# A change to a kernel

A Trainium2 kernel in raw Bass. Each change is traced through the code before it is run; then its result is given, and at the end why.

## The inputs

From the reference program:

~~~python
kernel_name = 'mk_xattn_ffn_d1_seqx_r8_46d296'
~~~

The reference program's inputs, by name, type and shape:

~~~text
x: float32 [4, 256, 128]
ctx_1024: float32 [4, 1601, 128]
L0_xattn_Wq: float32 [128, 128]
L0_xattn_bq: float32 [128]
L0_xattn_Wk: float32 [128, 128]
L0_xattn_bk: float32 [128]
L0_xattn_Wv: float32 [128, 128]
L0_xattn_bv: float32 [128]
L0_ffn_router_weight: float32 [8, 128]
L0_ffn_router_bias: float32 [8]
L0_ffn_gate_up_proj: float32 [8, 128, 512]
L0_ffn_gate_up_bias: float32 [8, 512]
L0_ffn_down_proj: float32 [8, 256, 128]
L0_ffn_down_bias: float32 [8, 128]
~~~

## The kernel

This version passes the check below. Parts that the changes do not touch are left out, as marked.

~~~python
import numpy as np
import concourse.bass as bass
from concourse import mybir
from contextlib import ExitStack
F32 = mybir.dt.float32
F32R = mybir.dt.float32r
ALU = mybir.AluOpType
ACT = mybir.ActivationFunctionType
AX = mybir.AxisListType
BATCHES, QUERIES, DIM = 4, 256, 128
KEYS = 1601
EXPERTS, HIDDEN, TOP_K = 8, 256, 2
P = 128
TILES = BATCHES * QUERIES // P
TPB = QUERIES // P
KT_FULL = KEYS // P
KT = KT_FULL + 1
K_REST = KEYS - KT_FULL * P
KEYS_EVEN = KEYS + KEYS % 2
SCALE = float(1.0 / np.sqrt(DIM).astype(np.float32))
CLIP = 100.0
EPS = 1e-5
ALPHA, LIMIT = 1.702, 7.0
E_BASE = float(np.float32(np.e))
_CW = KEYS // 4 // 2 * 2
SCORE_CHUNKS = [(c * _CW, _CW, _CW) for c in range(3)] + [(3 * _CW, KEYS - 3 * _CW, KEYS_EVEN - 3 * _CW)]
NCH = len(SCORE_CHUNKS)
PREP = [(0, 2), (2, 3), (5, 3)]
CTX_GROUPS = [(t, min(4, KT - t)) for t in range(0, KT, 4)]
PT_GROUPS = [(t, min(2, KT - t)) for t in range(0, KT, 2)]
CTX_FIRST = 4
PAIRS = EXPERTS // 2
WARM_UP = 10
HALF = TILES // 2
HTOK = HALF * P
STEPS = 2 * EXPERTS
PAIR_STEPS = [(0, 0), (1, 0), (0, 1), (1, 1)]
def _transpose_bank_uses():
    order = [("ctx", 0, g) for g in range(len(CTX_GROUPS))]
    for b in range(BATCHES + 1):
        for ctx_part, pt_part in (((0, 1), (0, 1, 2, 3)), ((2, 3), (4, 5, 6))):
            order += [("ctx", b + 1, g) for g in ctx_part if b + 1 < BATCHES]
            order += [("pt", b - 1, g) for g in pt_part if b >= 1]
    seen, found = [0, 0], {}
    for kind, b, g in order:
        found[kind, b, g] = (g % 2, seen[g % 2])
        seen[g % 2] += 1
    return found, seen
T_USE, T_TOTAL = _transpose_bank_uses()
def build(nc, x, ctx_in, att_w, more_w, rows, gu, dn, db, out):
    es = ExitStack()
    with es:
        def sb(name, shape, dt=F32):
            return es.enter_context(nc.sbuf_tensor(name, shape, dt))
        def sem(name):
            return es.enter_context(nc.semaphore(name))
        x_sb = sb("x_sb", [P, TILES, DIM])
        ctx_sb = [sb(f"ctx_sb{b}", [P, KT, DIM]) for b in range(BATCHES)]
        att_sb = sb("att_sb", [P, 2 * DIM + 2])
        wq_sb, wkT_sb, bqk_sb = att_sb[:, 0:DIM], att_sb[:, DIM:2 * DIM], att_sb[:, 2 * DIM:2 * DIM + 2]
        more_sb = sb("more_sb", [P, DIM + EXPERTS + EXPERTS * 4])
        wv_sb, wr_sb, gub_sb = more_sb[:, 0:DIM], more_sb[:, DIM:DIM + EXPERTS], more_sb[:, DIM + EXPERTS:]
        rows_sb = sb("rows_sb", [P, DIM + EXPERTS])
        bv_sb, rb_sb = rows_sb[:, 0:DIM], rows_sb[:, DIM:DIM + EXPERTS]
        bqs_sb = sb("bqs_sb", [P, 1])
        gu_sb = sb("gu_sb", [P, EXPERTS * 2 * HIDDEN])
        gub1_sb = sb("gub1_sb", [P, EXPERTS * 4])
        dn_sb = sb("dn_sb", [P, EXPERTS * 2 * DIM])
        db_sb = sb("db_sb", [EXPERTS, DIM])
        ident = sb("ident", [P, P])
        before = sb("before", [P, EXPERTS, EXPERTS])
# ... lines 72 to 78 left out
        shift = sb("shift", [P, TILES])
        xn = sb("xn", [P, TILES, DIM])
        stats2 = sb("stats2", [P, TILES, 6])
        mv2 = sb("mv2", [P, TILES, 2])
        ve2 = sb("ve2", [P, TILES])
        rstd2 = sb("rstd2", [P, TILES])
        xn2 = sb("xn2", [P, TILES, DIM])
        xT = sb("xT", [P, TILES * P])
        qT = sb("qT", [P, TILES * P])
        g_hi = sb("g_hi", [P, TILES * P], F32R)
        g_lo = sb("g_lo", [P, TILES * P], F32R)
        clip_hi = sb("clip_hi", [P, TILES])
        row_max = sb("row_max", [P, TILES, NCH + 1])
        neg_max = sb("neg_max", [P, TILES])
        row_sum = sb("row_sum", [P, TILES])
        inv_sum = sb("inv_sum", [P, TILES])
        ct_hi = [sb(f"ct_hi{i}", [P, KEYS_EVEN], F32R) for i in range(2)]
        ct_lo = [sb(f"ct_lo{i}", [P, KEYS_EVEN], F32R) for i in range(2)]
        sc = sb("sc", [P, TPB, KEYS_EVEN])
        pr = sb("pr", [P, 2, TPB, KEYS_EVEN])
        pT = sb("pT", [P, KT, TPB * P])
        oT = sb("oT", [P, TPB * P])
        xb = sb("xb", [P, TILES, DIM])
        x1 = sb("x1", [P, TILES, DIM])
        x2_hi = sb("x2_hi", [P, TILES * P], F32R)
        x2_lo = sb("x2_lo", [P, TILES * P], F32R)
# ... lines 105 to 107 left out
        lmax = sb("lmax", [P, TILES])
        ex = sb("ex", [P, TILES, EXPERTS])
        esum = sb("esum", [P, TILES])
        esum_inv = sb("esum_inv", [P, TILES])
        prob = sb("prob", [P, TILES, EXPERTS])
        beats = sb("beats", [P, HALF * EXPERTS, EXPERTS])
        ties = sb("ties", [P, HALF * EXPERTS, EXPERTS])
        rank = sb("rank", [P, TILES, EXPERTS])
        w_route = sb("w_route", [P, TILES, EXPERTS])
        w_scaled = sb("w_scaled", [P, TILES * EXPERTS])
        wT = sb("wT", [EXPERTS, TILES * P])
        w_hi = [sb(f"w_hi{i}", [P, 2 * HIDDEN], F32R) for i in range(2)]
        w_lo = [sb(f"w_lo{i}", [P, 2 * HIDDEN], F32R) for i in range(2)]
        gate = sb("gate", [P, 2, 2, HTOK])
        up = sb("up", [P, 2, 2, HTOK])
        act_t = [old[:].rearrange("p (c t) -> p c t", c=2) for old in (xT, qT)]
        y_sb = xn2[:].rearrange("p (k t) d -> p k (t d)", k=2)
        out_sb = xn
        S = [es.enter_context(nc.psum_tensor(f"S{i}", [P, 512], F32)) for i in range(4)]
        T = [es.enter_context(nc.psum_tensor(f"T{i}", [P, 512], F32)) for i in range(2)]
        O = es.enter_context(nc.psum_tensor("O", [P, 512], F32))
        M = es.enter_context(nc.psum_tensor("M", [P, 512], F32))
        BIAS = (O, M)
        bq_scaled = sem("bq_scaled")
        x0_in, x1_in, att_in, more_in = sem("x0_in"), sem("x1_in"), sem("att_in"), sem("more_in")
        ctx_in_s = [sem(f"ctx_in{b}") for b in range(BATCHES)]
        ctx_first_in = sem("ctx_first_in")
        rows_in, db_in, gu_in, dn_in, out_done = sem("rows_in"), sem("db_in"), sem("gu_in"), sem("dn_in"), sem("out_done")
        const_ready = sem("const_ready")
        pad_ready = sem("pad_ready")
        blank_ready = sem("blank_ready")
        var_ready, rstd_ready, xn_ready = sem("var_ready"), sem("rstd_ready"), sem("xn_ready")
        shift_ready = sem("shift_ready")
        stats2_ready, mv2_ready = sem("stats2_ready"), sem("mv2_ready")
        var2_ready, rstd2_ready, xn2_ready = sem("var2_ready"), sem("rstd2_ready"), sem("xn2_ready")
        xT_done, xT_copied, q_done, q_copied = sem("xT_done"), sem("xT_copied"), sem("q_done"), sem("q_copied")
        g_done, g_hi_ready, g_lo_ready = sem("g_done"), sem("g_hi_ready"), sem("g_lo_ready")
        t_done, t_free = [sem("t_done0"), sem("t_done1")], [sem("t_free0"), sem("t_free1")]
        ct_hi_ready = sem("ct_hi_ready")
        s_done, s_free = sem("s_done"), sem("s_free")
        negmax_ready, clipped, p_ready = sem("negmax_ready"), sem("clipped"), sem("p_ready")
        o_done, oT_copied, v_done, x1_ready = sem("o_done"), sem("oT_copied"), sem("v_done"), sem("x1_ready")
        xb_ready, inv_ready = sem("xb_ready"), sem("inv_ready")
        x2_done, x2_hi_ready, x2_lo_ready = sem("x2_done"), sem("x2_hi_ready"), sem("x2_lo_ready")
        r_done, logit_ready, ldiff_ready, exp_ready = sem("r_done"), sem("logit_ready"), sem("ldiff_ready"), sem("exp_ready")
        lmax_ready, esum_ready, esum_inv_ready = sem("lmax_ready"), sem("esum_ready"), sem("esum_inv_ready")
        prob_ready, beats_ready, route_ready = sem("prob_ready"), sem("beats_ready"), sem("route_ready")
        chain = sem("chain")
        w_ready = sem("w_ready")
        w_hi_ready = sem("w_hi_ready")
        gub1_ready = sem("gub1_ready")
        gu_done, gate_copied, up_copied = sem("gu_done"), sem("gate_copied"), sem("up_copied")
        silu_ready, up_clipped, act_ready = sem("silu_ready"), sem("up_clipped"), sem("act_ready")
        y_done, y_scaled, y_added = sem("y_done"), sem("y_scaled"), sem("y_added")
# ... lines 162 to 164 left out
        block = es.enter_context(nc.Block())
        x_v = x.rearrange("b (t p) d -> p (b t) d", p=P)
        out_v = out.rearrange("b (t p) d -> p (b t) d", p=P)
        SETUP_CONSTS = 6
        @block.sync
        def _(sp):
            sp.dma_start(x_sb[:, 0:TPB], x_v[:, 0:TPB]).then_inc(x0_in, 16)
            sp.dma_start(x_sb[:, TPB:TILES], x_v[:, TPB:TILES]).then_inc(x1_in, 16)
            for b in range(BATCHES):
                full = ctx_in[b, 0:KT_FULL * P, :].rearrange("(p t) d -> p t d", t=KT_FULL)
                if b == 0:
                    sp.dma_start(ctx_sb[b][:, 0:CTX_FIRST, :], full[:, 0:CTX_FIRST, :]).then_inc(ctx_first_in, 16)
                    full = full[:, CTX_FIRST:, :]
                sp.dma_start(ctx_sb[b][:, KT_FULL - full.shape[1]:KT_FULL, :], full).then_inc(ctx_in_s[b], 16)
                sp.dma_start(ctx_sb[b][0:K_REST, KT_FULL, :], ctx_in[b, KT_FULL * P:KEYS, :]).then_inc(ctx_in_s[b], 16)
                if b == 0:
                    sp.dma_start(rows_sb[:], rows.partition_broadcast(P)).then_inc(rows_in, 16)
                    sp.dma_start(more_sb[:], more_w).then_inc(more_in, 16)
            sp.dma_start(gu_sb[:].rearrange("p (e n) -> p e n", e=EXPERTS), gu.rearrange("e h n -> h e n")).then_inc(gu_in, 16)
            sp.dma_start(dn_sb[:].rearrange("p (e c h) -> p e c h", e=EXPERTS, c=2),
                         dn.rearrange("e (c p) h -> p e c h", p=P)).then_inc(dn_in, 16)
            sp.dma_start(db_sb[:], db).then_inc(db_in, 16)
            sp.wait_ge(first_half_ready, 1)
            sp.dma_start(out_v[:, 0:HALF], out_sb[:, 0:HALF]).then_inc(out_done, 16)
            for t in range(HALF, TILES, 2):
                sp.wait_ge(out_ready, t - HALF + 2)
                sp.dma_start(out_v[:, t:t + 2], out_sb[:, t:t + 2]).then_inc(out_done, 16)
            sp.wait_ge(out_done, 48)
        @block.gpsimd
        def _(pool):
            nc.gpsimd.memset(ident[:], 0.0).then_inc(const_ready, 1)
# ... lines 196 to 199 left out
            def inverse_root(dst, src, n, ready, k, then):
                pool.wait_ge(ready, k)
                nc.gpsimd.tensor_tensor(dst, src, minus_half[:, 0:n], ALU.pow).then_inc(then, 1)
            inverse_root(rstd[:, 0:TPB], ve[:, 0:TPB], TPB, var_ready, 1, rstd_ready)
            for j in range(1, len(PREP)):
                t0, n = PREP[j]
                inverse_root(rstd[:, t0:t0 + n], ve[:, t0:t0 + n], n, var_ready, j + 1, rstd_ready)
# ... lines 207 to 214 left out
            pool.wait_ge(rows_in, 16)
            nc.gpsimd.tensor_tensor(xb[:], x_sb[:], bv_sb.unsqueeze(1).to_broadcast([P, TILES, DIM]),
                                    ALU.add).then_inc(xb_ready, 1)
            def router_exponentials(b):
                s = slice(b * TPB, (b + 1) * TPB)
                pool.wait_ge(ldiff_ready, b + 1)
                nc.gpsimd.tensor_tensor(ex[:, s, :], e_base[:].rearrange("p (t e) -> p t e", e=EXPERTS),
                                        logit[:, s, :], ALU.pow).then_inc(exp_ready, 1)
            for b in range(BATCHES):
                s = slice(b * TPB, (b + 1) * TPB)
                inverse_root(rstd2[:, s], ve2[:, s], TPB, var2_ready, b + 1, rstd2_ready)
            for b in range(HALF // TPB, BATCHES):
                router_exponentials(b)
            def add_expert(step, k):
                _, h = PAIR_STEPS[k]
                pool.wait_ge(y_scaled, step + 1)
                acc = x1[:, h * HALF:(h + 1) * HALF, :].rearrange("p t d -> p (t d)")
                if not isinstance(step, int) or step >= 1:
                    pool.wait_ge(y_added, step)
                nc.gpsimd.tensor_tensor(acc, acc, y_sb[:, k % 2, :], ALU.add).then_inc(y_added, 1)
# ... lines 235 to 246 left out
        def _(act):
            act.dma_start(att_sb[:], att_w).then_inc(att_in, 16)
            act.wait_ge(pad_ready, 1)
            nc.scalar.activation(neg_max[:, 0:1], inv_sum[:, 0:1], ACT.Exp)
            def evict_q(j):
                t0, n = PREP[j]
                act.wait_ge(q_done, j + 1)
                act.wait_ge(bq_scaled, 1)
                nc.scalar.activation(qT[:, t0 * P:(t0 + n) * P], M[:, 0:n * P], ACT.Identity, bias=bqs_sb[:],
                                     scale=SCALE).then_inc(q_copied, 1)
            def normalise(j):
                t0, n = PREP[j]
                act.wait_ge(shift_ready, j)
                for t in range(t0, t0 + n):
                    ins = nc.scalar.activation(xn[:, t, :], x_sb[:, t, :], ACT.Identity, bias=shift[:, t:t + 1],
                                               scale=rstd[:, t:t + 1])
                ins.then_inc(xn_ready, 1)
            def copy_xT(j):
                t0, n = PREP[j]
                act.wait_ge(xT_done, j + 1)
                nc.scalar.activation(xT[:, t0 * P:(t0 + n) * P], M[:, 0:n * P], ACT.Copy).then_inc(xT_copied, 1)
            def split_g(j):
                t0, n = PREP[j]
                act.wait_ge(g_done, j + 1)
                nc.scalar.activation(g_hi[:, t0 * P:(t0 + n) * P], M[:, 0:n * P], ACT.Copy).then_inc(g_hi_ready, 1)
            def split_ctx(b, g):
                t0, n = CTX_GROUPS[g]
                bank, before_it = T_USE["ctx", b, g]
                w = min(n * P, KEYS - t0 * P)
                act.wait_ge(t_done[bank], before_it + 1)
                nc.scalar.activation(ct_hi[b % 2][:, t0 * P:t0 * P + w], T[bank][:, 0:w], ACT.Copy).then_inc(ct_hi_ready, 1)
            def exponentials(b, q):
                n = b * TPB + q
                act.wait_ge(clipped, n + 1)
                act.wait_ge(negmax_ready, n + 1)
                nc.scalar.activation(pr[:, b % 2, q, 0:KEYS], sc[:, q, 0:KEYS], ACT.Exp, bias=neg_max[:, n:n + 1],
                                     accum_out=row_sum[:, n:n + 1]).then_inc(p_ready, 1)
            def copy_pT(b, g):
                t0, n = PT_GROUPS[g]
                bank, before_it = T_USE["pt", b, g]
                rows = P if t0 < KT_FULL else K_REST
                act.wait_ge(t_done[bank], before_it + 1)
                nc.scalar.activation(pT[0:rows, t0:t0 + n, :].rearrange("p t q -> p (t q)"), T[bank][0:rows, 0:n * TPB * P],
                                     ACT.Copy).then_inc(t_free[bank], 1)
            def copy_oT(b):
                act.wait_ge(o_done, b + 1)
                nc.scalar.activation(oT[:], O[:, 0:TPB * P], ACT.Copy).then_inc(oT_copied, 1)
            def split_x2(b):
                act.wait_ge(x2_done, b + 1)
                nc.scalar.activation(x2_hi[:, b * QUERIES:(b + 1) * QUERIES], M[:, 0:QUERIES], ACT.Copy).then_inc(x2_hi_ready, 1)
            copy_xT(0)
            split_ctx(0, 0)
# ... lines 299 to 315 left out
            exponentials(0, 1)
            for b in range(1, BATCHES):
                if b + 1 < len(PREP):
                    copy_xT(b + 1)
                for g in range(4):
                    copy_pT(b - 1, g)
                if b + 1 < len(PREP):
                    evict_q(b + 1)
                if b + 1 < BATCHES:
                    split_ctx(b + 1, 2)
                    split_ctx(b + 1, 3)
                if b >= 2:
                    split_x2(b - 2)
                exponentials(b, 0)
                if b + 1 < len(PREP):
                    split_g(b + 1)
                for g in range(4, len(PT_GROUPS)):
                    copy_pT(b - 1, g)
                exponentials(b, 1)
                copy_oT(b - 1)
                if b + 2 < BATCHES:
                    split_ctx(b + 2, 0)
                    split_ctx(b + 2, 1)
            last = BATCHES - 1
            act.wait_ge(ldiff_ready, HALF // TPB)
            nc.scalar.activation(ex[:, 0:HALF, :], logit[:, 0:HALF, :], ACT.Exp).then_inc(exp_ready, 1)
            def ups(step, k, col, ih):
                act.wait_ge(gu_done, step * 4 + 2 * ih + 2)
                if not isinstance(step, int) or step >= 2:
                    act.wait_ge(act_ready, step * 2 - 2)
                nc.scalar.activation(up[:, k % 2, ih, :], S[2 * ih + 1][:], ACT.Identity,
                                     bias=gub1_sb[:, bass.ds(col + 2 + ih, 1)]).then_inc(up_copied, 1)
            def silus(step, k, ih):
                act.wait_ge(gate_copied, step * 2 + ih + 1)
                nc.scalar.activation(gate[:, k % 2, ih, :], gate[:, k % 2, ih, :], ACT.Silu,
                                     scale=ALPHA).then_inc(silu_ready, 1)
            def expert(step, k, col):
                for ih in range(2):
                    ups(step, k, col, ih)
                    silus(step, k, ih)
            def split_w_hi(step, k, e):
                act.wait_ge(gu_done, step * 4 + 4)
                nc.scalar.activation(w_hi[k % 2][:], gu_sb[:, bass.ds(e * (2 * HIDDEN), 2 * HIDDEN)],
                                     ACT.Copy).then_inc(w_hi_ready, 1)
            def copy_wT(h):
                act.wait_ge(wT_done, h + 1)
                nc.scalar.activation(wT[:, h * HTOK:(h + 1) * HTOK], BIAS[h][0:EXPERTS, :], ACT.Copy).then_inc(wT_copied, 1)
            def scale_y(step, k, e):
                _, h = PAIR_STEPS[k]
                act.wait_ge(y_done, step + 1)
                if not isinstance(step, int) or step >= 2:
                    act.wait_ge(y_added, step - 1)
                for t in range(HALF):
                    n = h * HALF + t
                    ins = nc.scalar.activation(y_sb[:, k % 2, t * DIM:(t + 1) * DIM], T[k % 2][:, t * DIM:(t + 1) * DIM],
                                               ACT.Copy, scale=w_scaled[:, bass.ds(e * TILES + n, 1)])
                ins.then_inc(y_scaled, 1)
            for g in range(3):
                copy_pT(last, g)
            act.wait_ge(gub1_ready, 1)
            ups(0, 0, 0, 0)
            copy_pT(last, 3)
# ... lines 378 to 391 left out
            for k in range(4):
                e, h = PAIR_STEPS[k]
                act.wait_ge(route_ready, h + 1)
                scale_y(k, k, e)
                s = k + 2
                e, h = PAIR_STEPS[s % 4]
                expert(s, s % 4, (s // 4 * 2 + e) * 4)
                if h == 1:
                    split_w_hi(s, s, 2 + e)
            with act.Fori(1, PAIRS - 1) as i:
                for k in range(4):
                    scale_y(i * 4 + k, k, i * 2 + PAIR_STEPS[k][0])
# ... lines 404 to 418 left out
        def _(dve):
            links = [0]
            def link(ins):
                links[0] += 1
                ins.then_inc(chain, 1)
                dve.wait_ge(chain, links[0])
            def moments(src, st, m, v, t0, n, then, negated=None):
                for t in range(t0, t0 + n):
                    ins = nc.vector.bn_stats(st[:, t, :], src[:, t, :])
                link(ins)
                for t in range(t0, t0 + n):
                    ins = nc.vector.bn_aggr(m[:, t, :], st[:, t, :])
                link(ins)
                if negated is not None:
                    nc.vector.tensor_scalar(negated[:, t0:t0 + n], m[:, t0:t0 + n, 0], -1.0, None, ALU.mult)
                nc.vector.tensor_scalar(v[:, t0:t0 + n], m[:, t0:t0 + n, 1], EPS, None, ALU.add).then_inc(then, 1)
            def normalise(dst, src, m, r, t0, n, ready, k, then):
                dve.wait_ge(ready, k)
                for t in range(t0, t0 + n):
                    ins = nc.vector.tensor_scalar(dst[:, t, :], src[:, t, :], m[:, t, 0:1], r[:, t:t + 1],
                                                  ALU.subtract, ALU.mult)
                ins.then_inc(then, 1)
            def split_g(j):
                t0, n = PREP[j]
                s = slice(t0 * P, (t0 + n) * P)
                dve.wait_ge(g_hi_ready, j + 1)
                nc.vector.tensor_tensor(g_lo[:, s], M[:, 0:n * P], g_hi[:, s].bitcast(F32), ALU.subtract)
                nc.vector.tensor_scalar(clip_hi[:, t0:t0 + n], M[:, 3 * P:3 * P + n], -1.0, CLIP, ALU.mult, ALU.add)
                nc.vector.tensor_scalar(row_max[:, t0:t0 + n, NCH], M[:, 3 * P:3 * P + n], -1.0, -CLIP,
                                        ALU.mult, ALU.add).then_inc(g_lo_ready, 1)
            def split_ctx(b, g):
                t0, n = CTX_GROUPS[g]
                bank, _ = T_USE["ctx", b, g]
                w = min(n * P, KEYS - t0 * P)
                s = slice(t0 * P, t0 * P + w)
                dve.wait_ge(ct_hi_ready, b * len(CTX_GROUPS) + g + 1)
                nc.vector.tensor_tensor(ct_lo[b % 2][:, s], T[bank][:, 0:w], ct_hi[b % 2][:, s].bitcast(F32),
                                        ALU.subtract).then_inc(t_free[bank], 1)
            def clip_scores(b, q, chunks=range(NCH)):
                n = b * TPB + q
                if chunks[0] == 0:
                    dve.wait_ge(g_lo_ready, prep_of(n) + 1)
                    if b >= 1:
                        dve.wait_ge(p_ready, n - TPB + 1)
                for c in chunks:
                    c0, w, _ = SCORE_CHUNKS[c]
                    dve.wait_ge(s_done, n * NCH + c + 1)
                    nc.vector.tensor_scalar(sc[:, q, c0:c0 + w], S[c][:, 0:w], clip_hi[:, n:n + 1], None, ALU.min, ALU.max,
                                            accum_out=row_max[:, n, c:c + 1]).then_inc(s_free, 1)
            def finish_scores(b, q, between=None):
                n = b * TPB + q
                dve.wait_ge(s_free, (n + 1) * NCH)
                nc.vector.tensor_reduce(neg_max[:, n:n + 1], row_max[:, n, :], AX.X, ALU.max, negate=True).then_inc(negmax_ready, 1)
                if between:
                    between()
                nc.vector.tensor_scalar(sc[:, q, 0:KEYS], sc[:, q, 0:KEYS], row_max[:, n, NCH:NCH + 1], None,
                                        ALU.max).then_inc(clipped, 1)
            def invert_sums(b):
                s = slice(b * TPB, (b + 1) * TPB)
                dve.wait_ge(p_ready, (b + 1) * TPB)
                nc.vector.reciprocal(inv_sum[:, s], row_sum[:, s]).then_inc(inv_ready, 1)
            def residual(b):
                dve.wait_ge(inv_ready, b + 1)
                dve.wait_ge(v_done, b + 1)
                dve.wait_ge(xb_ready, 1)
                for q in range(TPB):
                    n = b * TPB + q
                    ins = nc.vector.scalar_tensor_tensor(x1[:, n, :], O[:, q * DIM:(q + 1) * DIM], inv_sum[:, n:n + 1],
                                                         xb[:, n, :], ALU.mult, ALU.add)
                ins.then_inc(x1_ready, 1)
            def residual_stats(b):
                dve.wait_ge(x1_ready, b + 1)
                for n in range(b * TPB, (b + 1) * TPB):
                    ins = nc.vector.bn_stats(stats2[:, n, :], x1[:, n, :])
                ins.then_inc(stats2_ready, 1)
            def residual_mean(b):
                dve.wait_ge(stats2_ready, b + 1)
                for n in range(b * TPB, (b + 1) * TPB):
                    ins = nc.vector.bn_aggr(mv2[:, n, :], stats2[:, n, :])
                ins.then_inc(mv2_ready, 1)
            def residual_variance(b):
                s = slice(b * TPB, (b + 1) * TPB)
                dve.wait_ge(mv2_ready, b + 1)
                nc.vector.tensor_scalar(ve2[:, s], mv2[:, s, 1], EPS, None, ALU.add).then_inc(var2_ready, 1)
            def residual_moments(b):
                residual_stats(b)
                residual_mean(b)
                residual_variance(b)
            def split_x2(b):
                s = slice(b * QUERIES, (b + 1) * QUERIES)
                dve.wait_ge(x2_hi_ready, b + 1)
                nc.vector.tensor_tensor(x2_lo[:, s], M[:, 0:QUERIES], x2_hi[:, s].bitcast(F32),
                                        ALU.subtract).then_inc(x2_lo_ready, 1)
            def add_router_bias(b):
                s = slice(b * TPB, (b + 1) * TPB)
                dve.wait_ge(r_done, b + 1)
                dve.wait_ge(rows_in, 16)
                nc.vector.tensor_tensor(logit[:, s, :], M[:, 0:TPB * EXPERTS].rearrange("p (t e) -> p t e", e=EXPERTS),
                                        rb_sb.unsqueeze(1).to_broadcast([P, TPB, EXPERTS]), ALU.add).then_inc(logit_ready, 1)
            def logit_maximum(b):
                s = slice(b * TPB, (b + 1) * TPB)
                dve.wait_ge(logit_ready, b + 1)
                nc.vector.tensor_reduce(lmax[:, s], logit[:, s, :], AX.X, ALU.max).then_inc(lmax_ready, 1)
            def logit_differences(b):
                s = slice(b * TPB, (b + 1) * TPB)
                dve.wait_ge(lmax_ready, b + 1)
                nc.vector.tensor_tensor(logit[:, s, :], logit[:, s, :],
                                        lmax[:, s].unsqueeze(2).to_broadcast([P, TPB, EXPERTS]),
                                        ALU.subtract).then_inc(ldiff_ready, 1)
            def half(h):
                return slice(h * HALF, (h + 1) * HALF)
            def sum_exponentials(h):
                s = half(h)
                dve.wait_ge(exp_ready, 1 + 2 * h)
                nc.vector.tensor_reduce(esum[:, s], ex[:, s, :], AX.X, ALU.add).then_inc(esum_ready, 1)
            def invert_exponentials(h):
                s = half(h)
                dve.wait_ge(esum_ready, h + 1)
                nc.vector.reciprocal(esum_inv[:, s], esum[:, s]).then_inc(esum_inv_ready, 1)
            def route_probabilities(h):
                s = half(h)
                dve.wait_ge(esum_inv_ready, h + 1)
                nc.vector.tensor_tensor(prob[:, s, :], ex[:, s, :], esum_inv[:, s].unsqueeze(2).to_broadcast([P, HALF, EXPERTS]),
                                        ALU.mult).then_inc(prob_ready, 1)
            def route_compare(h):
                s = half(h)
                cube = [P, HALF, EXPERTS, EXPERTS]
                b4 = beats[:].rearrange("p (t e) j -> p t e j", e=EXPERTS)
                t4 = ties[:].rearrange("p (t e) j -> p t e j", e=EXPERTS)
                other, own = prob[:, s, :].unsqueeze(2).to_broadcast(cube), prob[:, s, :].unsqueeze(3).to_broadcast(cube)
                dve.wait_ge(const_ready, SETUP_CONSTS)
                dve.wait_ge(prob_ready, h + 1)
                link(nc.vector.tensor_tensor(t4, other, own, ALU.is_equal))
                nc.vector.tensor_tensor(b4, other, own, ALU.is_gt)
                link(nc.vector.tensor_tensor(t4, t4, before[:].unsqueeze(1).to_broadcast(cube), ALU.mult))
                nc.vector.tensor_tensor(beats[:], beats[:], ties[:], ALU.add).then_inc(beats_ready, 1)
            def route_weights(h):
                s = half(h)
                dve.wait_ge(beats_ready, h + 1)
                link(nc.vector.tensor_reduce(rank[:, s, :], beats[:].rearrange("p (t e) j -> p t e j", e=EXPERTS), AX.X, ALU.add))
                link(nc.vector.scalar_tensor_tensor(w_route[:, s, :], rank[:, s, :], float(TOP_K), prob[:, s, :],
                                                    ALU.is_lt, ALU.mult))
                nc.vector.tensor_scalar(w_scaled[:].rearrange("p (e t) -> p t e", t=TILES)[:, s, :], w_route[:, s, :],
                                        1.0 / ALPHA, None, ALU.mult).then_inc(route_ready, 1)
            def split_w_hi(e, buf):
                nc.vector.tensor_copy(w_hi[buf][:], gu_sb[:, bass.ds(e * (2 * HIDDEN), 2 * HIDDEN)]).then_inc(w_hi_ready, 1)
            def split_w_lo(e, buf):
                dve.wait_ge(w_hi_ready, e + 1)
                nc.vector.tensor_tensor(w_lo[buf][:], gu_sb[:, bass.ds(e * (2 * HIDDEN), 2 * HIDDEN)],
                                        w_hi[buf][:].bitcast(F32), ALU.subtract).then_inc(w_ready, 1)
            def prep_of(n):
                return next(j for j, (t0, m) in enumerate(PREP) if t0 <= n < t0 + m)
# ... lines 571 to 640 left out
            def gates(step, k, col, ih):
                dve.wait_ge(gu_done, step * 4 + 2 * ih + 1)
                nc.vector.tensor_scalar(gate[:, k % 2, ih, :], S[2 * ih][:], gub_sb[:, bass.ds(col + ih, 1)], LIMIT,
                                        ALU.add, ALU.min).then_inc(gate_copied, 1)
            def clip_ups(step, k, ih):
                dve.wait_ge(up_copied, step * 2 + ih + 1)
                nc.vector.tensor_scalar(up[:, k % 2, ih, :], up[:, k % 2, ih, :], 1.0 + LIMIT, 1.0 - LIMIT,
                                        ALU.min, ALU.max).then_inc(up_clipped, 1)
            def products(step, k, halves=range(2)):
                for ih in halves:
                    dve.wait_ge(up_clipped, step * 2 + ih + 1)
                    dve.wait_ge(silu_ready, step * 2 + ih + 1)
                    if not isinstance(step, int) or step >= 2:
                        dve.wait_ge(y_done, step - 1)
                    nc.vector.tensor_tensor(act_t[k % 2][:, ih, :], up[:, k % 2, ih, :], gate[:, k % 2, ih, :],
                                            ALU.mult).then_inc(act_ready, 1)
            def expert(step, k, col, split=None):
                for ih in range(2):
                    gates(step, k, col, ih)
                    clip_ups(step, k, ih)
                products(step, k, [0])
                if split is not None:
                    split_w_lo(split, k % 2)
                products(step, k, [1])
# ... lines 665 to 724 left out
            def add_bias(h):
                dve.wait_ge(db_done, h + 1)
                dve.wait_ge(y_added, STEPS - 3)
                s = slice(h * HALF, (h + 1) * HALF)
                nc.vector.tensor_tensor(x1[:, s, :], BIAS[h][:].rearrange("p (t d) -> p t d", d=DIM), x1[:, s, :],
                                        ALU.add).then_inc(bias_added, 1)
            col = i * 8 + 4
# ... lines 732 to 741 left out
            for t in range(HALF):
                n = HALF + t
                w = (EXPERTS - 2) * TILES + n
                nc.vector.scalar_tensor_tensor(x1[:, n, :], T[0][:, t * DIM:(t + 1) * DIM], w_scaled[:, w:w + 1],
                                               x1[:, n, :], ALU.mult, ALU.add).then_inc(y_tile_added, 1)
            for t in range(HALF):
# ... lines 748 to 750 left out
                w = (EXPERTS - 1) * TILES + n
                nc.vector.scalar_tensor_tensor(out_sb[:, n, :], S[t][:, 0:DIM], w_scaled[:, w:w + 1],
                                               x1[:, n, :], ALU.mult, ALU.add).then_inc(out_ready, 1)
        @block.tensor
        def _(pe):
            def three(dst, a_hi, a_lo, b_hi, b_lo):
                nc.tensor.matmul(dst, a_hi, b_hi, start=True, stop=False)
                nc.tensor.matmul(dst, a_hi, b_lo, start=False, stop=False)
                return nc.tensor.matmul(dst, a_lo, b_hi, start=False, stop=True)
            def transpose_xn(j):
                t0, n = PREP[j]
                if j == 0:
                    pe.wait_ge(const_ready, 3)
                else:
                    pe.wait_ge(g_lo_ready, j)
                pe.wait_ge(xn_ready, j + 1)
                for t in range(n):
                    ins = nc.tensor.transpose(M[:, t * P:(t + 1) * P], xn[:, t0 + t, :], ident[:])
                ins.then_inc(xT_done, 1)
            def project_q(j):
                t0, n = PREP[j]
                pe.wait_ge(att_in, 16)
                pe.wait_ge(xT_copied, j + 1)
                nc.tensor.matmul(M[:, 0:n * P], wq_sb, xT[:, t0 * P:(t0 + n) * P], start=True, stop=True).then_inc(q_done, 1)
            def fold_keys(j):
                t0, n = PREP[j]
                pe.wait_ge(q_copied, j + 1)
                nc.tensor.matmul(M[:, 0:n * P], wkT_sb, qT[:, t0 * P:(t0 + n) * P], start=True, stop=True)
                for t in range(n):
                    ins = nc.tensor.matmul(M[:, 3 * P + t:3 * P + t + 1], qT[:, (t0 + t) * P:(t0 + t + 1) * P],
                                           bqk_sb[:, 1:2], start=True, stop=True)
                ins.then_inc(g_done, 1)
            def transpose_ctx(b, g):
                t0, n = CTX_GROUPS[g]
                bank, before_it = T_USE["ctx", b, g]
                if b == 0 and t0 + n <= CTX_FIRST:
                    pe.wait_ge(ctx_first_in, 16)
                else:
                    pe.wait_ge(ctx_in_s[b], 32)
                if before_it:
                    pe.wait_ge(t_free[bank], before_it)
                for t in range(t0, t0 + n):
                    rows = P if t < KT_FULL else K_REST
                    ins = nc.tensor.transpose(T[bank][:, (t - t0) * P:(t - t0) * P + rows], ctx_sb[b][0:rows, t, :],
                                              ident[0:rows, 0:rows])
                ins.then_inc(t_done[bank], 1)
            def scores(b, q, chunks):
                n = b * TPB + q
                tok = slice(n * P, (n + 1) * P)
                if n == 0 and chunks[0] == 0:
                    pe.wait_ge(pad_ready, 1)
                if chunks[0] == 0:
                    pe.wait_ge(g_lo_ready, next(j for j, (t0, m) in enumerate(PREP) if t0 <= n < t0 + m) + 1)
                for c in chunks:
                    c0, _, w = SCORE_CHUNKS[c]
                    if q == 0:
                        bank, before_it = T_USE["ctx", b, (c0 + w - 1) // P // CTX_GROUPS[0][1]]
                        pe.wait_ge(t_free[bank], before_it + 1)
                    if n:
                        pe.wait_ge(s_free, (n - 1) * NCH + c + 1)
                    three(S[c][:, 0:w], g_hi[:, tok], g_lo[:, tok], ct_hi[b % 2][:, c0:c0 + w],
                          ct_lo[b % 2][:, c0:c0 + w]).then_inc(s_done, 1)
            def transpose_p(b, g):
                t0, n = PT_GROUPS[g]
                bank, before_it = T_USE["pt", b, g]
                pe.wait_ge(p_ready, (b + 1) * TPB)
                pe.wait_ge(t_free[bank], before_it)
                for t in range(t0, t0 + n):
                    rows = P if t < KT_FULL else K_REST
                    for q in range(TPB):
                        at = ((t - t0) * TPB + q) * P
                        ins = nc.tensor.transpose(T[bank][0:rows, at:at + P], pr[:, b % 2, q, t * P:t * P + rows], ident[:])
                ins.then_inc(t_done[bank], 1)
            def weighted_sum(b, g):
                t0, n = PT_GROUPS[g]
                bank, before_it = T_USE["pt", b, g]
                pe.wait_ge(t_free[bank], before_it + 1)
                if g == 0 and b:
                    pe.wait_ge(x1_ready, b)
                for t in range(t0, t0 + n):
                    rows = P if t < KT_FULL else K_REST
                    ins = nc.tensor.matmul(O[:, 0:TPB * P], ctx_sb[b][0:rows, t, :], pT[0:rows, t, :],
                                           start=(t == 0), stop=(t == KT - 1))
                if t == KT - 1:
                    ins.then_inc(o_done, 1)
            def project_v(b):
                pe.wait_ge(more_in, 16)
                pe.wait_ge(oT_copied, b + 1)
                for q in range(TPB):
                    ins = nc.tensor.matmul(O[:, q * DIM:(q + 1) * DIM], oT[:, q * P:(q + 1) * P], wv_sb, start=True, stop=True)
                ins.then_inc(v_done, 1)
            def transpose_x2(b):
                pe.wait_ge(xn2_ready, b + 1)
                if b:
                    pe.wait_ge(logit_ready, b)
                for q in range(TPB):
                    ins = nc.tensor.transpose(M[:, q * P:(q + 1) * P], xn2[:, b * TPB + q, :], ident[:])
                ins.then_inc(x2_done, 1)
            def router(b):
                pe.wait_ge(x2_lo_ready, b + 1)
                for q in range(TPB):
                    tok = slice((b * TPB + q) * P, (b * TPB + q + 1) * P)
                    ins = three(M[:, q * EXPERTS:(q + 1) * EXPERTS], x2_hi[:, tok], x2_lo[:, tok], wr_hi[:], wr_lo[:])
                ins.then_inc(r_done, 1)
# ... lines 855 to 864 left out
            def sum_part(b, part):
                for g in range(3) if part == 0 else range(3, len(PT_GROUPS)):
                    if part == 1 and g + 1 < len(PT_GROUPS):
                        transpose_p(b, g + 1)
                    weighted_sum(b, g)
                    if part == 0 and g < 2:
                        transpose_p(b, g + 2)
            scores(0, 0, range(NCH))
            transpose_xn(1)
            transpose_ctx(1, 0)
            transpose_ctx(1, 1)
            project_q(1)
            scores(0, 1, range(NCH))
            transpose_ctx(1, 2)
            transpose_ctx(1, 3)
            fold_keys(1)
            for b in range(1, BATCHES):
                if b + 1 < BATCHES:
                    transpose_ctx(b + 1, 0)
                    transpose_ctx(b + 1, 1)
                scores(b, 0, [0, 1])
                if 2 <= b < BATCHES - 1:
                    project_v(b - 2)
                scores(b, 0, [2])
                if b == BATCHES - 1:
                    project_v(b - 2)
                if b >= 2:
                    transpose_p(b - 1, 0)
                    transpose_p(b - 1, 1)
                scores(b, 0, [3])
                if b + 1 < len(PREP):
                    transpose_xn(b + 1)
                if b == 1:
                    transpose_p(0, 0)
                    transpose_p(0, 1)
                sum_part(b - 1, 0)
                if b + 1 < len(PREP):
                    project_q(b + 1)
                if b + 1 < BATCHES:
# ... lines 904 to 914 left out
            def gate_up(step, k, ih, loads):
# ... lines 916 to 920 left out
                for part in range(2):
                    if isinstance(step, int) and step == 0:
                        if ih == 0 and part == 0:
                            pe.wait_ge(s_free, TILES * NCH)
                    else:
                        pe.wait_ge(up_copied if part else gate_copied, step * 2 + ih - 1)
                    col = slice((part * 2 + ih) * P, (part * 2 + ih + 1) * P)
                    three(S[2 * ih + part][:], w_hi[buf][:, col], w_lo[buf][:, col], x2_hi[:, tok], x2_lo[:, tok]).then_inc(gu_done, 1)
            def down(step, k, e, tiles_apart=False):
# ... lines 930 to 933 left out
                for t in range(HALF):
                    for ih in range(2):
                        if t == 0:
                            pe.wait_ge(act_ready, step * 2 + ih + 1)
                        dst = S[t][:, 0:DIM] if tiles_apart else T[k % 2][:, t * DIM:(t + 1) * DIM]
                        ins = nc.tensor.matmul(dst, act_t[k % 2][:, ih, t * P:(t + 1) * P],
                                               dn_sb[:, bass.ds((e * 2 + ih) * DIM, DIM)], start=(ih == 0), stop=(ih == 1))
                    if tiles_apart:
                        ins.then_inc(y_tile_done, 1)
                if not tiles_apart:
                    ins.then_inc(y_done, 1)
            def transpose_weights(h):
                pe.wait_ge(route_ready, h + 1)
                for t in range(HALF):
                    ins = nc.tensor.transpose(BIAS[h][0:EXPERTS, t * P:(t + 1) * P], w_route[:, h * HALF + t, :], ident[:])
                ins.then_inc(wT_done, 1)
            def routed_bias(h):
                pe.wait_ge(db_in, 16)
                pe.wait_ge(wT_copied, h + 1)
                for t in range(HALF):
                    n = h * HALF + t
                    ins = nc.tensor.matmul(BIAS[h][:, t * DIM:(t + 1) * DIM], wT[:, n * P:(n + 1) * P], db_sb[:],
                                           start=True, stop=True)
                ins.then_inc(db_done, 1)
# ... lines 958 to 968 left out
            gate_up(1, 1, 1, 2)
            pe.wait_ge(x1_ready, BATCHES)
            transpose_weights(0)
            transpose_x2(last)
# ... lines 973 to 987 left out
            i = PAIRS - 1
            pe.wait_ge(logit_ready, BATCHES)
            transpose_weights(1)
            for k in range(4):
                down(i * 4 + k, k, i * 2 + PAIR_STEPS[k][0], tiles_apart=(k == 3))
                s = k + 2
                if s < 4:
                    for ih in range(2):
                        gate_up(i * 4 + s, s, ih, i * 2 + PAIR_STEPS[s][0] + 1)
                if k == 0:
                    routed_bias(1)
def kernel(x, ctx_1024, L0_xattn_Wq, L0_xattn_bq, L0_xattn_Wk, L0_xattn_bk, L0_xattn_Wv, L0_xattn_bv,
           L0_ffn_router_weight, L0_ffn_router_bias, L0_ffn_gate_up_proj, L0_ffn_gate_up_bias,
           L0_ffn_down_proj, L0_ffn_down_bias):
    import concourse.bacc as bacc
    from concourse.bass_utils import run_bass_kernel_spmd
    a = np.ascontiguousarray
    arrays = {
        "in_x": a(x), "in_ctx": a(ctx_1024),
        "in_att_w": a(np.concatenate([L0_xattn_Wq, np.asarray(L0_xattn_Wk).T, np.asarray(L0_xattn_bq)[:, None],
                                      np.asarray(L0_xattn_bk)[:, None]], axis=1)),
        "in_more_w": a(np.concatenate([L0_xattn_Wv, np.asarray(L0_ffn_router_weight).T,
                                       np.asarray(L0_ffn_gate_up_bias).reshape(EXPERTS * 4, P).T], axis=1)),
        "in_rows": a(np.concatenate([L0_xattn_bv, L0_ffn_router_bias])),
        "in_gu": a(L0_ffn_gate_up_proj), "in_dn": a(L0_ffn_down_proj), "in_db": a(L0_ffn_down_bias),
    }
    nc = bacc.Bacc("TRN2", target_bir_lowering=False, num_devices=1)
    args = [nc.dram_tensor(n, v.shape, mybir.dt.from_np(v.dtype), kind="ExternalInput").ap() for n, v in arrays.items()]
    out = nc.dram_tensor("out_x", (BATCHES, QUERIES, DIM), F32, kind="ExternalOutput").ap()
    build(nc, *args, out)
    r = run_bass_kernel_spmd(nc, [arrays], core_ids=[0])
    return r.results[0]["out_x"]
~~~

## The check

Each version is built for the chip and then run in the instruction-level simulator with its race detector on. The run must end, and the outputs must be finite and agree with the reference within bounds. A version can fail by a data race, a semaphore race, a deadlock, NaN or inf, wrong values, a read of memory that it has not written, or a refusal by the build. The simulator fills memory that was never written with NaN and refuses most reads of bytes that still belong to an earlier tile.

## Change 1, to the kernel above

~~~diff
--- before.py
+++ after.py
@@ -29,6 +29,7 @@
 CTX_GROUPS = [(t, min(4, KT - t)) for t in range(0, KT, 4)]
 PT_GROUPS = [(t, min(2, KT - t)) for t in range(0, KT, 2)]
 CTX_FIRST = 4
+KEYS_LOADED = (2, 3)
 PAIRS = EXPERTS // 2
 WARM_UP = 10
 HALF = TILES // 2
@@ -39,7 +40,7 @@
     order = [("ctx", 0, g) for g in range(len(CTX_GROUPS))]
     for b in range(BATCHES + 1):
         for ctx_part, pt_part in (((0, 1), (0, 1, 2, 3)), ((2, 3), (4, 5, 6))):
-            order += [("ctx", b + 1, g) for g in ctx_part if b + 1 < BATCHES]
+            order += [("ctx", b + 1, g) for g in ctx_part if b + 1 < BATCHES and b + 1 not in KEYS_LOADED]
             order += [("pt", b - 1, g) for g in pt_part if b >= 1]
     seen, found = [0, 0], {}
     for kind, b, g in order:
@@ -47,7 +48,7 @@
         seen[g % 2] += 1
     return found, seen
 T_USE, T_TOTAL = _transpose_bank_uses()
-def build(nc, x, ctx_in, att_w, more_w, rows, gu, dn, db, out):
+def build(nc, x, ctx_in, ctxT_in, att_w, more_w, rows, gu, dn, db, out):
     es = ExitStack()
     with es:
         def sb(name, shape, dt=F32):
@@ -120,6 +121,7 @@
         w_lo = [sb(f"w_lo{i}", [P, 2 * HIDDEN], F32R) for i in range(2)]
         gate = sb("gate", [P, 2, 2, HTOK])
         up = sb("up", [P, 2, 2, HTOK])
+        keysT = {b: old[:].rearrange("p k c t -> p (k c t)")[:, 0:KEYS_EVEN] for b, old in zip(KEYS_LOADED, (gate, up))}
         act_t = [old[:].rearrange("p (c t) -> p c t", c=2) for old in (xT, qT)]
         y_sb = xn2[:].rearrange("p (k t) d -> p k (t d)", k=2)
         out_sb = xn
@@ -132,6 +134,7 @@
         x0_in, x1_in, att_in, more_in = sem("x0_in"), sem("x1_in"), sem("att_in"), sem("more_in")
         ctx_in_s = [sem(f"ctx_in{b}") for b in range(BATCHES)]
         ctx_first_in = sem("ctx_first_in")
+        keysT_in = {b: sem(f"keysT_in{b}") for b in KEYS_LOADED}
         rows_in, db_in, gu_in, dn_in, out_done = sem("rows_in"), sem("db_in"), sem("gu_in"), sem("dn_in"), sem("out_done")
         const_ready = sem("const_ready")
         pad_ready = sem("pad_ready")
@@ -143,7 +146,7 @@
         xT_done, xT_copied, q_done, q_copied = sem("xT_done"), sem("xT_copied"), sem("q_done"), sem("q_copied")
         g_done, g_hi_ready, g_lo_ready = sem("g_done"), sem("g_hi_ready"), sem("g_lo_ready")
         t_done, t_free = [sem("t_done0"), sem("t_done1")], [sem("t_free0"), sem("t_free1")]
-        ct_hi_ready = sem("ct_hi_ready")
+        ct_hi_ready, keys_lo_ready = sem("ct_hi_ready"), sem("keys_lo_ready")
         s_done, s_free = sem("s_done"), sem("s_free")
         negmax_ready, clipped, p_ready = sem("negmax_ready"), sem("clipped"), sem("p_ready")
         o_done, oT_copied, v_done, x1_ready = sem("o_done"), sem("oT_copied"), sem("v_done"), sem("x1_ready")
@@ -177,6 +180,8 @@
                     full = full[:, CTX_FIRST:, :]
                 sp.dma_start(ctx_sb[b][:, KT_FULL - full.shape[1]:KT_FULL, :], full).then_inc(ctx_in_s[b], 16)
                 sp.dma_start(ctx_sb[b][0:K_REST, KT_FULL, :], ctx_in[b, KT_FULL * P:KEYS, :]).then_inc(ctx_in_s[b], 16)
+                if b + 1 in KEYS_LOADED:
+                    sp.dma_start(keysT[b + 1], ctxT_in[b + 1]).then_inc(keysT_in[b + 1], 16)
                 if b == 0:
                     sp.dma_start(rows_sb[:], rows.partition_broadcast(P)).then_inc(rows_in, 16)
                     sp.dma_start(more_sb[:], more_w).then_inc(more_in, 16)
@@ -271,10 +276,20 @@
                 nc.scalar.activation(g_hi[:, t0 * P:(t0 + n) * P], M[:, 0:n * P], ACT.Copy).then_inc(g_hi_ready, 1)
             def split_ctx(b, g):
                 t0, n = CTX_GROUPS[g]
+                if b in KEYS_LOADED:
+                    return split_keysT(b, g)
                 bank, before_it = T_USE["ctx", b, g]
                 w = min(n * P, KEYS - t0 * P)
                 act.wait_ge(t_done[bank], before_it + 1)
                 nc.scalar.activation(ct_hi[b % 2][:, t0 * P:t0 * P + w], T[bank][:, 0:w], ACT.Copy).then_inc(ct_hi_ready, 1)
+            def split_keysT(b, g):
+                t0, n = CTX_GROUPS[g]
+                w = min(n * P, KEYS - t0 * P)
+                if g == 0:
+                    act.wait_ge(keysT_in[b], 16)
+                    act.wait_ge(s_done, (b - 1) * TPB * NCH)
+                nc.scalar.activation(ct_hi[b % 2][:, t0 * P:t0 * P + w], keysT[b][:, t0 * P:t0 * P + w],
+                                     ACT.Copy).then_inc(ct_hi_ready, 1)
             def exponentials(b, q):
                 n = b * TPB + q
                 act.wait_ge(clipped, n + 1)
@@ -448,10 +463,14 @@
                                         ALU.mult, ALU.add).then_inc(g_lo_ready, 1)
             def split_ctx(b, g):
                 t0, n = CTX_GROUPS[g]
-                bank, _ = T_USE["ctx", b, g]
                 w = min(n * P, KEYS - t0 * P)
                 s = slice(t0 * P, t0 * P + w)
                 dve.wait_ge(ct_hi_ready, b * len(CTX_GROUPS) + g + 1)
+                if b in KEYS_LOADED:
+                    nc.vector.tensor_tensor(ct_lo[b % 2][:, s], keysT[b][:, s], ct_hi[b % 2][:, s].bitcast(F32),
+                                            ALU.subtract).then_inc(keys_lo_ready, 1)
+                    return
+                bank, _ = T_USE["ctx", b, g]
                 nc.vector.tensor_tensor(ct_lo[b % 2][:, s], T[bank][:, 0:w], ct_hi[b % 2][:, s].bitcast(F32),
                                         ALU.subtract).then_inc(t_free[bank], 1)
             def clip_scores(b, q, chunks=range(NCH)):
@@ -781,6 +800,8 @@
                                            bqk_sb[:, 1:2], start=True, stop=True)
                 ins.then_inc(g_done, 1)
             def transpose_ctx(b, g):
+                if b in KEYS_LOADED:
+                    return
                 t0, n = CTX_GROUPS[g]
                 bank, before_it = T_USE["ctx", b, g]
                 if b == 0 and t0 + n <= CTX_FIRST:
@@ -803,7 +824,10 @@
                     pe.wait_ge(g_lo_ready, next(j for j, (t0, m) in enumerate(PREP) if t0 <= n < t0 + m) + 1)
                 for c in chunks:
                     c0, _, w = SCORE_CHUNKS[c]
-                    if q == 0:
+                    if q == 0 and b in KEYS_LOADED:
+                        pe.wait_ge(keys_lo_ready, KEYS_LOADED.index(b) * len(CTX_GROUPS)
+                                   + (c0 + w - 1) // P // CTX_GROUPS[0][1] + 1)
+                    elif q == 0:
                         bank, before_it = T_USE["ctx", b, (c0 + w - 1) // P // CTX_GROUPS[0][1]]
                         pe.wait_ge(t_free[bank], before_it + 1)
                     if n:
@@ -827,6 +851,8 @@
                 pe.wait_ge(t_free[bank], before_it + 1)
                 if g == 0 and b:
                     pe.wait_ge(x1_ready, b)
+                if g == 0 and b in KEYS_LOADED:
+                    pe.wait_ge(ctx_in_s[b], 32)
                 for t in range(t0, t0 + n):
                     rows = P if t < KT_FULL else K_REST
                     ins = nc.tensor.matmul(O[:, 0:TPB * P], ctx_sb[b][0:rows, t, :], pT[0:rows, t, :],
@@ -1002,8 +1028,13 @@
     import concourse.bacc as bacc
     from concourse.bass_utils import run_bass_kernel_spmd
     a = np.ascontiguousarray
+    ctx = np.asarray(ctx_1024)
+    ctxT = np.zeros((BATCHES, DIM, KEYS_EVEN), np.float32)
+    ctxT[:, :, 0:KT_FULL * P] = (ctx[:, 0:KT_FULL * P].reshape(BATCHES, P, KT_FULL, DIM)
+                                 .transpose(0, 3, 2, 1).reshape(BATCHES, DIM, KT_FULL * P))
+    ctxT[:, :, KT_FULL * P:KEYS] = ctx[:, KT_FULL * P:].transpose(0, 2, 1)
     arrays = {
-        "in_x": a(x), "in_ctx": a(ctx_1024),
+        "in_x": a(x), "in_ctx": a(ctx_1024), "in_ctxT": ctxT,
         "in_att_w": a(np.concatenate([L0_xattn_Wq, np.asarray(L0_xattn_Wk).T, np.asarray(L0_xattn_bq)[:, None],
                                       np.asarray(L0_xattn_bk)[:, None]], axis=1)),
         "in_more_w": a(np.concatenate([L0_xattn_Wv, np.asarray(L0_ffn_router_weight).T,
~~~

### Trace

1. The diff, in order.
- `KEYS_LOADED = (2, 3)` is a new constant.
- `_transpose_bank_uses` drops `("ctx", 2, g)` and `("ctx", 3, g)`, which changes `T_USE` and `T_TOTAL` for banks T0 and T1.
- `build` takes `ctxT_in`.
- `keysT` maps 2 to a view of `gate` and 3 to a view of `up`, columns 0:1602.
- New semaphores: `keysT_in[2]`, `keysT_in[3]`, `keys_lo_ready`.
- SP loads `keysT[2]` in trip b=1 and `keysT[3]` in trip b=2.
- ACT `split_ctx` goes to `split_keysT` for b=2,3 and writes `ct_hi[b % 2]` from SBUF.
- DVE `split_ctx` reads `keysT[b]` and increments `keys_lo_ready`.
- PE `transpose_ctx` returns early for b=2,3.
- PE `scores` waits on `keys_lo_ready`.
- PE `weighted_sum` gains a wait on `ctx_in_s[b]`.
- The host builds `in_ctxT`.

2. Shapes. KEYS=1601, KT_FULL=12, K_REST=65, KT=13, KEYS_EVEN=1602. `gate` and `up` are [P,2,2,512], so 2048 elements per partition, and 1602 fits. `ctxT_in[b+1]` is [128,1602] in rows of 6408 bytes, matching the destination. No SBUF is added. Each DMA spans 128 partitions with contiguous rows, far below the descriptor limit. The `arrays` order x, ctx, ctxT, att_w matches the signature.

3. Does the host layout match the key order of `pr` and `ctx_sb`? `ctx_sb` uses `"(p t) d -> p t d"` with t=12, so tile t, partition p holds key 12p+t, and a transpose puts it in column 128t+p. The host does `reshape(B,P,12,DIM).transpose(0,3,2,1)`, giving (B, d, t, p), so column 128t+p holds key 12p+t. The tail puts key 1536+p in column 1536+p, as the separate K_REST DMA does. The layouts agree.

4. Operand legality. The ACT Copy reads fp32 SBUF and writes F32R SBUF. The DVE subtract has two SBUF inputs, both starting at partition 0, so the different-quadrant case in the Trainium skill's VectorE page does not arise. `split_w_lo` has the same form. Column 1601 of `ct_hi`/`ct_lo` is read by chunk 3 (1200 + 402). Group 3 writes w=65 columns, 1536 to 1600, so the pad column stays as it was set before `pad_ready`, which PE waits for at n=0. The buffers' later owners do not touch it.

5. Can ACT overwrite `ct_hi` while PE still reads it? For b=2 the buffer is 0, read last by `scores(0,1)`. The wait is `s_done >= (2-1)*2*4 = 8`, the last chunk of `scores(0,1)`. For b=3 the buffer is 1, and the wait is 16, the last chunk of `scores(1,1)`. Matmuls complete in program order per the Trainium skill's TensorE page, and only PE increments `s_done`. The wait is at g=0, and groups 1 to 3 follow it on ACT. `ct_lo` is written after `ct_hi_ready`, hence after the same wait. This closes at `act.wait_ge(s_done, (b - 1) * TPB * NCH)`.

6. Could that wait deadlock? The ACT call of `split_ctx(2,0)` is in lines left out, before the b=1 trip. The old code waited there for `t_done` of ctx(2,0), which PE issues at the start of trip b=1, after `scores(0,1)`, `fold_keys(1)` and the ctx(1,*) transposes. Reaching s_done 8 needs only a shorter prefix of the same PE stream, so the new wait is weaker at the same place. For b=3, the ACT call comes after `exponentials(1,1)`, which already needs all scores of batch 1 and so s_done 16. `keysT_in` depends on SP loads issued with no preceding waits. No cycle arises.

7. Counts. ACT still increments `ct_hi_ready` once per (b,g), so DVE's `b*4+g+1` gives 9..12 for b=2 and 13..16 for b=3. `keys_lo_ready` takes 1..4 for b=2 and 5..8 for b=3, from DVE alone. Chunk ends: 399//128=3 gives group 0; 799//128=6 gives 1; 1199//128=9 gives 2; 1601//128=12 gives 3. PE waits 1,2,3,4 for b=2 and 5,6,7,8 for b=3. Each chunk lies within groups completed by that count. The q=1 scores follow on PE. Correct data are covered.

8. T bank bookkeeping. Bank 0: ctx(0,0),(0,2),(1,0),(1,2) occupy 0..3, then pt(0,0),(0,2),(0,4),(0,6) occupy 4..7, pt(1,0) is 8, and the total is 20. Bank 1: four ctx uses, then three pt uses per batch, total 16. `transpose_p(0,0)` waits t_free[0] >= 4, given by four DVE splits. `copy_pT(0,0)` waits t_done[0] >= 5 and raises t_free to 5. `transpose_p(0,2)` waits 5. `transpose_p(1,0)` waits 8, raised by `copy_pT(0,6)` in ACT's b=1 trip. Only one increment can be pending per bank at a time, so ACT and DVE sharing `t_free` causes no ambiguity. PE's printed order in `sum_part` keeps g, g+2 and then g+1, matching this. `T_TOTAL` is recomputed for whatever unseen line uses it.

9. Waits lost with `transpose_ctx(2|3)`. `ctx_in_s[b] >= 32` protected PE's read of `ctx_sb[b]` in `weighted_sum`; it is restored there at g==0 for both batches, before tile 0. The `t_free` waits protected T alone; pt uses wait themselves. M: `project_q`, `fold_keys` and `router` each wait for their own M readers, and `transpose_xn(2)` waits `g_lo_ready` 2. O: `weighted_sum` waits `x1_ready`. S: `s_free`. None leans on a ctx transpose.

10. Did ACT lean on the lost `t_done` waits? `pT` for batch b is rewritten after `t_done` of `transpose_p(b,g)`, which PE issues after `weighted_sum(b-1,*)`. `pr[0]` is rewritten by `exponentials(2,0)` after ACT itself waited for transpose_p(0,6) in `copy_pT(0,6)`. `oT` waits `o_done`, after `project_v` of the previous batch on PE. All remain covered.

11. The reused buffers. Is `gate` or `up` overwritten early? `gates(0,..)` on DVE waits `gu_done`, and step 0 of `gate_up` waits `s_free >= 32`, behind all scores. ACT's read of `keysT[2]` precedes DVE's split through `ct_hi_ready`, and that split precedes `gates` on DVE. `ups(0,0,0,0)` on ACT writes `up`; DVE's last read of `keysT[3]` gives keys_lo_ready 8, which PE waits for in `scores(3,0,[3])` before any step-0 `gate_up`, and ACT waits `gu_done >= 2`. The DMA writes are complete before both through `keysT_in`. `gate_up` is partly left out, but its printed `s_free` wait carries this. An earlier unseen writer of `gate` or `up` cannot be shown; both belong to the expert stage in all printed lines.

12. Visibility of the loaded bytes. ACT waits the full 16 on a semaphore used by one DMA, as the Trainium skill's DMA page requires. DVE reads `keysT` only after ACT's completed split of the same group. Nothing unwritten is read: `keysT` columns 0..1600 all come from the host array.

13. Weighing. No fault was found. The riskiest new access is the load of transposed keys into `up`, later written by `ups`; it is closed by `pe.wait_ge(keys_lo_ready, ...)` followed by the `s_free` wait of `gate_up` and ACT's `gu_done` wait. The `ct_hi` overwrite is closed by the `s_done` wait. What remains is risk in the lines left out, chiefly the order of DVE calls. The forecast is a pass.

Verdict before the run: it passes the check (chance of passing: 88 in 100).

### Result

The version passed the check. It also gave the right result on a Trainium2 chip.

## Why change 1 passed

A near version failed with a semaphore race:

~~~text
SemaphoreRace: The program ends on core 0 but no engine of the core is ordered after these semaphore increments. Wait for each on core 0 before the program ends (a plain Pool drain also waits for Pool's own DMAs):
  semaphore $107 ctx_in2: SP (I-63) (incremented it to 32)
  semaphore $108 ctx_in3: SP (I-66) (incremented it to 32)
~~~

From that version to this one:

~~~diff
--- before.py
+++ after.py
@@ -852,4 +852,6 @@
                 if g == 0 and b:
                     pe.wait_ge(x1_ready, b)
+                if g == 0 and b in KEYS_LOADED:
+                    pe.wait_ge(ctx_in_s[b], 32)
                 for t in range(t0, t0 + n):
                     rows = P if t < KT_FULL else K_REST
~~~

The easiest place to break was the input load of `ctx_sb[2]` and `ctx_sb[3]`. In the kernel before the change, PE waited for those loads in `transpose_ctx` with `pe.wait_ge(ctx_in_s[b], 32)`. The early `return` for `KEYS_LOADED` removes that wait, yet `weighted_sum` still reads `ctx_sb[b][0:rows, t, :]`. The new keys arrive on `keysT_in[b]`, another semaphore, which says nothing about `ctx_sb[b]`.

The line that keeps it right is `pe.wait_ge(ctx_in_s[b], 32)` under `if g == 0 and b in KEYS_LOADED`. For these batches two DMAs add 16 each, so 32 means both have landed. It stands before tile 0 on PE's queue, so it covers all 13 tiles.

The near version differs only by that wait. Its message names `ctx_in2` and `ctx_in3`, each raised to 32, with no engine ordered after them at the program's end. SP's last wait is on `out_done` only. The rule that decides is the message's: before the program ends, some engine of the core must be ordered after each DMA's increment. The message names no pair of the matmul's read of `ctx_sb[b]` and the load. The DMA page of the Trainium skill ties landed data to the full completion count.

The trace in hindsight. The forecast was right. Step 9 decided it: it listed the waits that left with `transpose_ctx` and found `ctx_in_s[b]` restored in `weighted_sum` at g==0. It treated that wait as cover for the data only, and did not mention that it also orders the increments before the program's end, which is what the near run reported. Step 4 (pad column), step 6 (the place of the batch 2 split on ACT), step 8 (`T_TOTAL` uses), step 10 (the tail of PE's trip) and step 11 (`gate_up`, earlier writers of `gate` and `up`) rested partly on left-out lines. The pass settles those doubts for the simulator; the right result on the chip is one observation that agrees.

To carry over. When a change skips the instruction that first consumed a DMA's data, list the waits that went with it, and check that every remaining reader, and the program's end, is still ordered after that DMA's full semaphore count.
